# A change to a kernel

A Trainium2 kernel in raw Bass. Each change is traced through the code before it is run; then its result is given, and at the end why.

## The inputs

From the reference program:

~~~python
kernel_name = 'mk_xattn_ffn_d1_seqx_r2_6a9774'
~~~

The reference program's inputs, by name, type and shape:

~~~text
x: float32 [8, 512, 2048]
ctx_4096: float32 [8, 512, 2048]
L0_ffn_gate: float32 [8, 16]
L0_ffn_kernel: float32 [2048, 2048]
L0_ffn_bias: float32 [2048]
L0_ffn_lora_A: float32 [16, 32, 2048]
L0_ffn_lora_B: float32 [16, 2048, 32]
L0_ffn_lora_A_shared: float32 [32, 2048]
L0_ffn_lora_B_shared: float32 [2048, 32]
~~~

## The kernel

This version passes the check below. Parts that the changes do not touch are left out, as marked.

~~~python
from contextlib import ExitStack
import concourse.bass as bass
import numpy as np
from concourse import mybir
FP32 = mybir.dt.float32
FP16 = mybir.dt.float16
F32R = mybir.dt.float32r
U32 = mybir.dt.uint32
ALU = mybir.AluOpType
ACT = mybir.ActivationFunctionType
AXX = mybir.AxisListType.X
P = 128
B, L, D = 8, 512, 2048
TT = L // P
GC = 512
GPB = D // GC
NG = B * GPB
CT = GC // P
HALF = L // 2
TOPK = int(2 * np.log(L))
NT = B * TT
KT = D // P
NL, RANK = 16, 32
EPS = 1e-5
NEG = float(np.float32(-3.0e38))
WSCALE = 2.0 ** 14
TSCALE = 2.0 ** 10
QSCALE = 2.0 ** 9
HSCALE = 1024.0
AXSCALE = 2.0 ** -17
ER, EI, OR, OI = range(4)
TURN = (2, 3, 0, 1)
assert TT == 4 and GPB == 4 and CT == 4 and 8 < TOPK <= 16
def dft_tables():
# ... lines 35 to 37 left out
    odd = 2 * np.pi * n * (2 * f + 1) / L
    alt = (-1.0) ** np.arange(HALF)
    fwd = np.zeros((HALF, 4, P))
    fwd[:, ER], fwd[:, EI], fwd[:, OR], fwd[:, OI] = np.cos(even), -np.sin(even), np.cos(odd), -np.sin(odd)
    fwd_w = fwd * TSCALE
    fwd[:, EI, 0] = alt
    fwd_w[:, EI, 0] = -alt * TSCALE
    inv = np.zeros((P, 4, HALF))
    inv[:, ER], inv[:, EI] = 2 * np.cos(even).T / L, -2 * np.sin(even).T / L
    inv[:, OR], inv[:, OI] = 2 * np.cos(odd).T / L, -2 * np.sin(odd).T / L
    inv[0, ER] = 1.0 / L
    inv[0, EI] = alt / L
    def lay(a, dt):
        return np.ascontiguousarray(a.reshape(2, P, 4, P).transpose(1, 0, 2, 3), dtype=dt)
    high = fwd_w.astype(np.float16).astype(np.float64)
    pair = np.stack([lay(high, np.float16), lay(fwd_w - high, np.float16)], axis=1)
    return lay(fwd, np.float32), pair, np.ascontiguousarray(inv, dtype=np.float32)
def ahead(b, g, k):
    c = (g + k) // GPB
    return (b + c if c else b), (g + k) % GPB
def piece(b, g, h):
    return 2 * GPB * b + 2 * g + h - GPB * B
def later(b, i):
    return not (isinstance(b, int) and b == 0 and i == 0)
def build(nc, x, ctx, gate, w, bias, lora_ab, lora_as, lora_bsT, fwd_tab, inv_tab, eye, nyq_mask, fwd_pair, out):
    x2 = nc.dram_tensor("x2_scratch", [B, L, D + 1024], FP32).ap()[:, :, 0:D]
    ab_first = nc.dram_tensor("ab_first_scratch", [P, 2, 512], FP32).ap()
    b_next = nc.dram_tensor("b_next_scratch", [P, 512], FP32).ap()
    w_pair = nc.dram_tensor("w_pair_scratch", [2, KT, P, D + 1024], FP16).ap()[:, :, :, 0:D]
# ... lines 67 to 72 left out
    with ExitStack() as outer:
        def sb(name, shape, dt=FP32, where=outer):
            return where.enter_context(nc.sbuf_tensor(name, shape, dt))
        def sem(name, where=outer):
            return where.enter_context(nc.semaphore(name))
        ident = sb("ident", [P, P])
        ones = sb("ones", [P, P])
# ... lines 80 to 89 left out
        ps = outer.enter_context(nc.psum_tensor("ps", [P, 8, 512], FP32))
        mid = ExitStack()
        ft = sb("ft", [P, 2, 4, P], FP32, mid)
        fp = sb("fp", [P, 2, 2, 4, P], FP16, mid)
        it = sb("it", [P, 4, HALF], FP32, mid)
        nyq = sb("nyq", [P, 1], FP32, mid)
        xg = sb("xg", [P, 2, TT, GC], FP32, mid)
        cg_at = -(-nc.sbuf_base // 32) * 32
        cg = sb("cg", [P, 2, TT, GC], FP32, mid)
        cgl = nc.alloc_sbuf_tensor_at("cgl", [P, 2, TT, GC], F32R, offset=cg_at)
        vrow = sb("vrow", [P, GC], FP32, mid)
# ... lines 101 to 105 left out
        def load_ctx(sp, b, g):
            sp.dma_start(cg[:, g % 2, :, :], ctx_g[b, :, :, g * GC:(g + 1) * GC]).then_inc(s_c[g % 2], 16)
        def load_x(sp, b, g):
            sp.dma_start(xg[:, g % 2, :, :], x_g[b, :, :, g * GC:(g + 1) * GC]).then_inc(s_x[g % 2], 16)
# ... lines 110 to 112 left out
        def load_v_row(sp, b, g):
            sp.dma_start(vrow[:, :], ctx[b, L - 1, g * GC:(g + 1) * GC].partition_broadcast(P)).then_inc(s_v, 16)
        with ExitStack() as st:
            qa = sb("qa", [P, 2, GC], FP32, st)
            qh = sb("qh", [P, 4, GC], FP16, st)
            fth = sb("fth", [P, 2, 4, P], F32R, st)
            ftl = sb("ftl", [P, 2, 4, P], F32R, st)
            fnh = sb("fnh", [P, 2, 2, P], F32R, st)
            fnl = sb("fnl", [P, 2, 2, P], F32R, st)
            uh = sb("uh", [P, 4, GC], F32R, st)
            xv = sb("xv", [P, TT, GC], FP32, st)
            spe = sb("spe", [P, 2, 2, 3, GC], FP32, st)
            spo = sb("spo", [P, 2, 2, 2, GC], FP32, st)
            mr = sb("mr", [P, 4, GC], FP32, st)
            mi = sb("mi", [P, 4, GC], FP32, st)
            mhr = sb("mhr", [P, 2, GC], FP32, st)
            mhi = sb("mhi", [P, 2, GC], FP32, st)
            cp = sb("cp", [P, 4, GC], FP32, st)
            op = sb("op", [P, 2, 4, GC], FP32, st)
# ... lines 132 to 138 stand in the diff
            zsum = sb("zsum", [P, CT], FP32, st)
            rz = sb("rz", [P, CT], FP32, st)
            xrow = sb("xrow", [P, D], FP32, st)
            wsum = sb("wsum", [P, KT], FP32, st)
            wtop = sb("wtop", [P, 4], FP32, st)
            rsum = sb("rsum", [P, TT], FP32, st)
            nm1 = sb("nm1", [P, TT], FP32, st)
            ssq = sb("ssq", [P, TT], FP32, st)
            eps1 = sb("eps1", [P, 1], FP32, st)
            ve1 = sb("ve1", [P, TT], FP32, st)
            bn1 = sb("bn1", [P, 2 * TT, TT * 6], FP32, st)
            mv1 = sb("mv1", [P, 2 * TT, 2], FP32, st)
            var_eps = sb("var_eps", [P, 2 * TT], FP32, st)
            negmean = sb("negmean", [P, 2 * TT], FP32, st)
            gsc = sb("gsc", [P, 1], FP32, st)
# ... lines 154 to 159 stand in the diff
                       op[:, 0, :, :].rearrange("p a c -> p (a c)"), op[:, 1, :, :].rearrange("p a c -> p (a c)")]
            x_second = [a[:, :, :].rearrange("p a c -> p (a c)") for a in (wd, cp, eo, cr)]
            s_xs = [[sem(f"s_xs{i}{k}", st) for k in range(TT)] for i in range(2)]
            s_gate = sem("s_gate", st)
            s_ab0 = sem("s_ab0", st)
            gate_ok = sem("gate_ok", st)
            half_ok = sem("half_ok", st)
            var_ok = sem("var_ok", st)
            first_ok = sem("first_ok", st)
            top_spec = sem("top_spec", st)
            row_max = sem("row_max", st)
            top_read = sem("top_read", st)
            s_xr = sem("s_xr", st)
            s_st = sem("s_st", st)
# ... lines 174 to 191 left out
            row_sum = sem("row_sum", st)
            row_mean = sem("row_mean", st)
            eps_ok = sem("eps_ok", st)
            cprod = sem("cprod", st)
            cp_sum = sem("cp_sum", st)
            cp_turn = sem("cp_turn", st)
            corr_spec = sem("corr_spec", st)
            corr_out = sem("corr_out", st)
            own = sem("own", st)
            max_ok = sem("max_ok", st)
            nmax_ok = sem("nmax_ok", st)
            top12_ok = sem("top12_ok", st)
            z_ok = sem("z_ok", st)
            rz_ok = sem("rz_ok", st)
# ... lines 206 to 212 stand in the diff
            oprod = sem("oprod", st)
            pair_sum = sem("pair_sum", st)
            op_sum = sem("op_sum", st)
            hi_sum = sem("hi_sum", st)
            out_spec = sem("out_spec", st)
            out_add = sem("out_add", st)
            row_used = sem("row_used", st)
            ve_ok = sem("ve_ok", st)
            rsn_ok = sem("rsn_ok", st)
            s_wx = sem("s_wx", st)
            wx_used = sem("wx_used", st)
            top_ok = sem("top_ok", st)
            topall_ok = sem("topall_ok", st)
            scale_ok = sem("scale_ok", st)
            wch_ok = sem("wch_ok", st)
            wcl_ok = sem("wcl_ok", st)
            with nc.Block() as block:
                @block.sync
                def _(sp):
# ... lines 232 to 241 left out
                    def load_residual(b, g):
                        sp.dma_start(xv[:, :, :], x_g[b, :, :, g * GC:(g + 1) * GC]).then_inc(s_xr, 16)
# ... lines 244 to 258 left out
                    def step(b, g, more, lead, far, last, rows, convert):
                        n = GPB * b + g
                        if far:
                            load_row(*ahead(b, g, 3))
                            load_query(*ahead(b, g, 3))
# ... lines 264 to 267 left out
                        elif rows:
                            sp.wait_ge(row_used, n + 1)
                            nb, nt = ahead(b, g, 1)
# ... lines 271 to 275 left out
                        if not last:
                            load_context(*ahead(b, g, 4))
                        if not convert:
                            sp.wait_ge(wx_used, n + 1)
                            nb, nt = ahead(b, g, 1)
                            sp.dma_start(xrow[:, :], x_g[nb + 2, :, nt, :]).then_inc(s_xrow, 16)
                        if convert:
                            store_weights(b, g, 1)
                            if lead:
                                sp.wait_ge(s_wst, 32 * piece(b, g, 1) + 32)
                                load_weights(*ahead(b, g, 1), 0)
                        sp.wait_ge(out_add, 4 * n + 4)
                        sp.dma_start(x2_g[b, :, :, g * GC:(g + 1) * GC], xv[:, :, :]).then_inc(s_st, 16)
                        if lead:
                            sp.wait_ge(s_st, 16 * n + 16)
                            load_residual(*ahead(b, g, 1))
# ... lines 292 to 297 left out
                    sp.dma_start(fp[:, :, :, :, :], fwd_pair).then_inc(s_tabs, 16)
# ... lines 299 to 301 left out
                    sp.dma_start(ident[:, :], eye).then_inc(s_tabs, 16)
# ... lines 303 to 314 left out
                    with sp.Fori(1, B // 2) as b:
# ... lines 316 to 328 left out
                    sp.wait_ge(s_st, 16 * NG)
# ... lines 330 to 332 left out
                def _(pool):
                    def subtract_row(b, g):
# ... lines 335 to 337 left out
                        row = vrow[:, :].unsqueeze(1).broadcast_to([P, 2, GC])
                        for h in (1, 0):
                            nc.gpsimd.tensor_tensor(cg[:, k, 2 * h:2 * h + 2, :], cg[:, k, 2 * h:2 * h + 2, :], row, ALU.subtract).then_inc(u_sub, 1)
                    def rest_of_u(b, g):
                        m, k = GPB * b + g, g % 2
                        for i, h in enumerate((1, 0)):
# ... lines 344 to 353 left out
                    def rest_of_q(b, g):
                        m, k = GPB * b + g, g % 2
                        pool.wait_ge(q_fold, 2 * m + 2)
                        for h, src in enumerate((qa[:, :, :], xg[:, k, 0:2, :])):
# ... lines 358 to 366 left out
                    def out_sums(b, g):
# ... lines 368 to 370 left out
                        for h, (re, im) in enumerate(((mr, mi), (wd, mr))):
# ... lines 372 to 402 left out
                    def step(b, g, more, lead, far, rows):
                        if more:
                            fold_q(*ahead(b, g, 2))
                        if lead:
                            corr_sums(*ahead(b, g, 1))
                        out_sums(b, g)
                        if far:
                            subtract_row(*ahead(b, g, 3))
                        if rows and g == GPB - 1:
                            next_rows(b)
                        if more:
                            rest_of_q(*ahead(b, g, 2))
                        if far:
                            rest_of_u(*ahead(b, g, 3))
                    nc.gpsimd.memset(half[:, :], -0.5).then_inc(half_ok, 1)
                    nc.gpsimd.memset(eps1[:, :], EPS * QSCALE ** -2).then_inc(eps_ok, 1)
                    nc.gpsimd.memset(ones[:, :], 1.0).then_inc(eps_ok, 1)
# ... lines 420 to 434 left out
                    with pool.Fori(1, B // 2) as b:
                        for g in range(GPB):
                            step(b, g, True, True, True, True)
                    with pool.Fori(B // 2, B - 2) as b:
# ... lines 439 to 445 left out
                def _(act):
                    def normalise(b, g):
                        k = g % 2
                        if g == 0 and later(b, g):
# ... lines 450 to 453 left out
                            nc.scalar.activation(rsb[:, :], rsn[:, :], ACT.Copy).then_inc(cols_ok, 1)
                            nc.scalar.activation(nbb[:, :], nbn[:, :], ACT.Copy).then_inc(cols_ok, 1)
# ... lines 456 to 461 left out
                        for t in range(TT):
                            if first:
                                act.wait_ge(s_xs[0][t], 16)
                            src = x_first[t][:, g * GC:(g + 1) * GC] if first else xg[:, k, t, :]
                            nc.scalar.activation(xg[:, k, t, :], src, ACT.Identity,
                                                 bias=nbb[:, t:t + 1], scale=rsb[:, t:t + 1]).then_inc(q_norm, 1)
                    def high_of_q(b, g):
# ... lines 469 to 471 left out
                        for h, src in enumerate((qa[:, :, :], xg[:, k, 0:2, :])):
                            act.wait_ge(q_fold, 2 * m + h + 1)
                            nc.scalar.activation(qh[:, 2 * h:2 * h + 2, :], src, ACT.Copy).then_inc(q_hi, 1)
                    def high_of_u(b, g):
# ... lines 476 to 478 left out
                        for i, h in enumerate((1, 0)):
                            act.wait_ge(u_sub, 2 * m + i + 1)
                            nc.scalar.activation(uh[:, 2 * h:2 * h + 2, :], cg[:, k, 2 * h:2 * h + 2, :], ACT.Copy).then_inc(u_hi, 1)
                    def turn_row(b, g):
                        m = GPB * b + g
                        act.wait_ge(cp_sum, 2 * m + 2)
                        nc.scalar.activation(cp[0:1, EI, :], cp[0:1, EI, :], ACT.Copy, scale=-1.0).then_inc(cp_turn, 1)
                    def store_spectrum(b, g, which):
# ... lines 487 to 492 left out
                        nc.scalar.activation(spe[:, k, which, 0::2, :], ps[:, even, :].unsqueeze(1).broadcast_to([P, 2, GC]),
                                             ACT.Copy).then_inc(kept, 1)
                        act.wait_ge(spec, 4 * m + 2)
                        nc.scalar.activation(spe[:, k, which, 1, :], ps[:, even + 1, :], ACT.Copy, scale=nyq[:, 0:1]).then_inc(kept, 1)
                        act.wait_ge(kept, 4 * m + 1)
                        nc.scalar.activation(spe[0:1, k, which, 2, :], ps[0:1, even + 1, :], ACT.Copy).then_inc(kept, 1)
# ... lines 499 to 501 left out
                        nc.scalar.activation(spo[:, k, which, :, :], ps[:, odd:odd + 2, :], ACT.Copy, scale=(-1.0, 1.0)[which]).then_inc(kept, 1)
                    def corr_to_sbuf(b, g):
                        m = GPB * b + g
                        if later(b, g):
                            act.wait_ge(w_ready, 4 * m)
                        for j in range(CT):
                            act.wait_ge(corr_spec, 4 * m + j + 1)
                            nc.scalar.activation(eo[:, j, :], ps[:, TURN[j], :], ACT.Copy).then_inc(corr_out, 1)
                    def exponentials(b, g):
                        m = GPB * b + g
                        act.wait_ge(max_ok, m + 1)
                        nc.scalar.activation(nmax[:, :], m16[:, :, 0], ACT.Copy, scale=-1.0 / (QSCALE * TSCALE)).then_inc(nmax_ok, 1)
                        act.wait_ge(nmax_ok, m + 1)
                        for j in range(CT):
                            nc.scalar.activation(ps[:, j, :], cr[:, j, :], ACT.Exp, bias=nmax[:, j:j + 1],
                                                 scale=1.0 / (QSCALE * TSCALE)).then_inc(exp_ok, 1)
                    def sums_of_top(b, g):
                        m = GPB * b + g
                        act.wait_ge(top12_ok, m + 1)
                        for j in range(CT):
                            nc.scalar.activation(m12[:, j, :], m16[:, j, 0:TOPK], ACT.Exp, bias=nmax[:, j:j + 1],
                                                 scale=1.0 / (QSCALE * TSCALE), accum_out=zsum[:, j:j + 1]).then_inc(z_ok, 1)
                    def divide_w(b, g):
                        m = GPB * b + g
                        act.wait_ge(rz_ok, m + 1)
# ... lines 527 to 539 stand in the diff
                            act.wait_ge(s_wst, 32 * m)
                        else:
                            act.wait_ge(scale_ok, 1)
                        act.wait_ge(s_wc, 16 * m + 16)
                        nc.scalar.activation(wch[:, :], wc[:, :], ACT.Copy, scale=w_scale[:, 0:1]).then_inc(wch_ok, 1)
                    def sum_of_weights(b, g):
                        n = GPB * b + g
                        act.wait_ge(s_wx, 16 * n + 16)
                        nc.scalar.activation(xrow[:, :], xrow[:, :], ACT.Abs, accum_out=wsum[:, bass.ds(n, 1)]).then_inc(wx_used, 1)
                    def row_statistics(b, g):
                        n = GPB * b + g
                        if g == 0 and later(b, g):
                            act.wait_ge(rsn_ok, 2 * b)
                        act.wait_ge(s_xrow, 16 * n + 16)
                        nc.scalar.activation(xrow[:, :], xrow[:, :], ACT.Copy, accum_out=rsum[:, g:g + 1]).then_inc(row_sum, 1)
                        act.wait_ge(row_sum, n + 1)
                        nc.scalar.activation(nm1[:, g:g + 1], rsum[:, g:g + 1], ACT.Copy, scale=-1.0 / D).then_inc(row_mean, 1)
                        act.wait_ge(row_mean, n + 1)
                        nc.scalar.activation(xrow[:, :], xrow[:, :], ACT.Square, bias=nm1[:, g:g + 1], accum_out=ssq[:, g:g + 1]).then_inc(row_used, 1)
                        if g == GPB - 1:
                            act.wait_ge(row_used, n + 1)
                            nc.scalar.activation(ve1[:, :], ssq[:, :], ACT.Identity, bias=eps1[:, 0:1], scale=QSCALE ** -2 / D).then_inc(ve_ok, 1)
                    def step(b, g, more, lead, far, rows, convert):
# ... lines 563 to 565 left out
                        if more:
                            high_of_q(*ahead(b, g, 2))
                        if rows:
                            row_statistics(b, g)
                        if lead:
                            turn_row(*ahead(b, g, 1))
                        if far:
                            normalise(*ahead(b, g, 3))
                        if lead:
                            corr_to_sbuf(*ahead(b, g, 1))
                        if convert:
                            weights_high(b, g, 1)
                        if more:
                            store_spectrum(*ahead(b, g, 2), 1)
                            store_spectrum(*ahead(b, g, 2), 0)
                        if lead:
                            exponentials(*ahead(b, g, 1))
                        if far:
                            high_of_u(*ahead(b, g, 3))
                        if lead:
                            sums_of_top(*ahead(b, g, 1))
                            divide_w(*ahead(b, g, 1))
# ... lines 588 to 590 left out
                    nc.scalar.activation(fth[:, :, :, :], ft[:, :, :, :], ACT.Copy).then_inc(tab_hi, 1)
                    nc.scalar.activation(fnh[:, :, :, :], ft[:, :, OR:OI + 1, :], ACT.Copy, scale=-1.0).then_inc(tab_hi, 1)
                    act.wait_ge(tab_lo, 1)
                    nc.scalar.activation(fnl[:, :, :, :], ftl[:, :, OR:OI + 1, :], ACT.Copy, scale=-1.0).then_inc(tab_hi, 1)
                    high_of_u(0, 0)
                    store_spectrum(0, 0, 1)
                    normalise(0, 0)
                    normalise(0, 1)
                    store_spectrum(0, 0, 0)
                    high_of_q(0, 0)
                    high_of_u(0, 1)
                    high_of_q(0, 1)
                    turn_row(0, 0)
                    corr_to_sbuf(0, 0)
                    store_spectrum(0, 1, 1)
                    store_spectrum(0, 1, 0)
                    exponentials(0, 0)
                    sums_of_top(0, 0)
                    divide_w(0, 0)
                    normalise(0, 2)
                    high_of_u(0, 2)
# ... lines 612 to 618 stand in the diff
                        step(B // 2, g, True, True, True, True, True)
                    for g in range(GPB):
                        step(B - 3, g, True, True, True, True, True)
                    for g in range(GPB):
                        step(B - 2, g, True, True, True, False, True)
                    for g in range(GPB):
                        step(B - 1, g, g + 2 < GPB, g + 1 < GPB, g + 3 < GPB, False, True)
                @block.tensor
                def _(pe):
                    def forward_u(kind, k, part, fresh):
                        for r in range(2):
                            row = 2 * part + r
                            if fresh or kind < OR:
                                high, rest = fth[:, r, kind, :], ftl[:, r, kind, :]
                            else:
                                high, rest = fnh[:, r, kind - OR, :], fnl[:, r, kind - OR, :]
                            for i, (tab, val) in enumerate(((high, uh[:, row, :]), (rest, uh[:, row, :]), (high, cgl[:, k, row, :]))):
                                last = nc.tensor.matmul(ps[:, TURN[kind], :], tab, val, start=(fresh and r == 0 and i == 0),
                                                        stop=(r == 1 and i == 2), skip_group_check=not fresh)
                        return last
                    def forward_pair(bank, kind, pair, part):
# ... lines 640 to 645 stand in the diff
                        m, k = GPB * b + g, g % 2
                        pe.wait_ge(u_lo, 2 * m + 1)
                        for i in range(4):
                            if later(b, g):
                                pe.wait_ge(corr_out, 4 * m - 3 + i)
                            forward_u(i, k, 1, True).then_inc(c_spec, 1)
                    def v_spectrum(b, g):
                        m, k = GPB * b + g, g % 2
                        pe.wait_ge(u_lo, 2 * m + 2)
                        for i in range(4):
                            pe.wait_ge(c_out, 4 * m + (1, 3, 4, 4)[i])
                            forward_u(i, k, 0, False).then_inc(a_spec, 1)
                    def q_spectrum(b, g):
                        m, k = GPB * b + g, g % 2
                        pe.wait_ge(q_lo, 2 * m + 2)
                        if later(b, g) and not later(b, g - 1):
                            pe.wait_ge(cprod, 4)
                        for i in range(4):
# ... lines 664 to 692 stand in the diff
                        if not later(b, g):
                            pe.wait_ge(v_out, 4)
                        for j in range(CT):
                            if later(b, g):
                                pe.wait_ge(oprod, 8 * m - (6 if j < 2 else 4))
                            for h in range(2):
                                for i in range(2):
                                    s = 2 * h + i
                                    last = nc.tensor.matmul(ps[:, TURN[j], h * HALF:(h + 1) * HALF], cp[:, s, j * P:(j + 1) * P],
                                                            it[:, s, :], start=(i == 0), stop=(i == 1))
                            last.then_inc(corr_spec, 1)
                    def output(b, g):
                        n = GPB * b + g
                        pe.wait_ge(hi_sum, 2 * n + 2)
                        for t in TURN:
                            pe.wait_ge(op_sum, 6 * n + (4 if t > 1 else 6))
                            for s in range(4):
                                last = nc.tensor.matmul(ps[:, 4 + TURN[t], :], it[:, s, (t % 2) * P:(t % 2 + 1) * P], op[:, t // 2, s, :],
# ... lines 711 to 717 stand in the diff
                        if lead:
                            correlation(*ahead(b, g, 1))
                        if more:
                            c_spectrum(*ahead(b, g, 2))
                            v_spectrum(*ahead(b, g, 2))
                        output(b, g)
                    pe.wait_ge(tab_hi, 3)
                    pe.wait_ge(tab_lo, 1)
                    c_spectrum(0, 0)
                    v_spectrum(0, 0)
                    pe.wait_ge(s_tabs, 48)
                    q_spectrum(0, 0)
                    correlation(0, 0)
                    c_spectrum(0, 1)
# ... lines 732 to 746 left out
                def _(dve):
# ... lines 748 to 762 left out
                    def largest_weight():
                        dve.wait_ge(wx_used, KT)
                        nc.vector.tensor_reduce(wtop[:, 0:1], wsum[:, :], AXX, ALU.max).then_inc(top_ok, 1)
                        dve.wait_ge(top_spec, 1)
                        nc.vector.tensor_reduce(wtop[0:1, 1:2], ps[0:1, 3, 0:P], AXX, ALU.max).then_inc(row_max, 1)
                        dve.wait_ge(topall_ok, 1)
                        nc.vector.tensor_scalar(wtop[:, 2:3], ps[:, 3, P:P + 1], 1e-30, None, ALU.max).then_inc(top_read, 1)
                    def weight_scales():
                        dve.sem_clear(own)
                        dve.wait_ge(top_read, 1)
                        nc.vector.tensor_scalar(wtop[:, 2:3].bitcast(U32), wtop[:, 2:3].bitcast(U32), 0x7F800000, None, ALU.bitwise_and).then_inc(own, 1)
                        dve.wait_ge(own, 1)
                        nc.vector.reciprocal(wtop[:, 3:4], wtop[:, 2:3]).then_inc(own, 1)
                        nc.vector.tensor_scalar(w_back[:, :], wtop[:, 2:3], 1.0 / (16384.0 * HSCALE), None, ALU.mult)
                        dve.wait_ge(own, 2)
                        nc.vector.tensor_scalar(w_scale[:, :], wtop[:, 3:4], 16384.0, None, ALU.mult).then_inc(scale_ok, 1)
# ... lines 779 to 787 left out
                                                           op0=ALU.mult, op1=ALU.add).then_inc(gate_ok, 1)
                    def first_statistics(b):
                        dve.sem_clear(own)
                        for t in range(TT):
                            dve.wait_ge(s_xs[b][t], 16)
                            for c in range(TT):
                                last = nc.vector.bn_stats(bn1[:, TT * b + t, 6 * c:6 * c + 6], (x_first, x_second)[b][t][:, c * 512:(c + 1) * 512])
                            last.then_inc(own, 1)
                        dve.wait_ge(own, TT)
                        for t in range(TT):
                            last = nc.vector.bn_aggr(mv1[:, TT * b + t, :], bn1[:, TT * b + t, :])
                        last.then_inc(own, 1)
                        dve.wait_ge(own, TT + 1)
                        cols = slice(b * TT, (b + 1) * TT)
                        nc.vector.tensor_scalar(negmean[:, cols], mv1[:, cols, 0], -1.0, None, ALU.mult)
# ... lines 803 to 813 stand in the diff
                        split = "p (a r) c -> p a r c"
                        both = ps[:, 0:4, :].rearrange(split, a=2)
                        dve.wait_ge(c_out, 4 * n + 4)
                        if later(b, g):
                            dve.wait_ge(op_sum, 6 * n)
                        dve.wait_ge(w_spec, 8 * n + 4)
                        nc.vector.tensor_tensor(mr[:, :, :].rearrange(split, a=2), both, spe[:, k, :, 0:2, :], ALU.mult).then_inc(oprod, 1)
                        nc.vector.tensor_tensor(mi[:, :, :].rearrange(split, a=2), both, spe[:, k, :, 1:3, :], ALU.mult).then_inc(oprod, 1)
                        nc.vector.tensor_tensor(mhr[:, :, :], ps[:, 0:2, :], spe[:, k, 1, 0:2, :], ALU.mult).then_inc(oprod, 1)
                        nc.vector.tensor_tensor(mhi[:, :, :], ps[:, 0:2, :], spe[:, k, 1, 1:3, :], ALU.mult).then_inc(oprod, 1)
                    def products_odd(b, g, lead):
                        n, k = GPB * b + g, g % 2
                        split = "p (a r) c -> p a r c"
                        both = ps[:, 4:8, :].rearrange(split, a=2)
                        dve.wait_ge(w_spec, 8 * n + 8)
                        nc.vector.tensor_tensor(wd[:, :, :].rearrange(split, a=2), both, spo[:, k, :, :, :], ALU.mult).then_inc(oprod, 1)
                        dve.wait_ge(cp_sum, 2 * n + (4 if lead else 2))
# ... lines 831 to 838 left out
                        nc.vector.tensor_tensor(op[:, 1, OR, :], ps[:, 6, :], cr[:, 0, :], ALU.add).then_inc(hi_sum, 1)
                        dve.wait_ge(oprod, 8 * n + 8)
                        nc.vector.tensor_tensor(op[:, 1, OI, :], ps[:, 7, :], cr[:, 1, :], ALU.subtract).then_inc(hi_sum, 1)
                    def top_lags(b, g, convert, adapter):
# ... lines 843 to 847 left out
                        nc.vector.tensor_tensor(cr[:, :, 0:HALF], eo[:, :, 0:HALF], eo[:, :, HALF:L], ALU.add).then_inc(own, 1)
                        nc.vector.tensor_tensor(cr[:, :, HALF:L], eo[:, :, 0:HALF], eo[:, :, HALF:L], ALU.subtract).then_inc(own, 1)
                        dve.wait_ge(own, 2)
                        for j in range(CT):
                            nc.vector.max(m16[:, j, 0:8], cr[:, j, :]).then_inc(own, 1)
                        for j in range(CT):
                            dve.wait_ge(own, 6 if j == 0 else j + 3)
                            nc.vector.match_replace(eo[:, j, :], m16[:, j, 0:8], cr[:, j, :], NEG).then_inc(max_ok if j == 0 else own, 1)
                        for i, j in enumerate((1, 2, 3, 0)):
                            dve.wait_ge(own, min(7 + i, 9))
                            nc.vector.max(m16[:, j, 8:16], eo[:, j, :]).then_inc(own, 1)
                        dve.wait_ge(own, 13)
                        nc.vector.memset(m16[:, :, TOPK:16], NEG).then_inc(own, 1)
                        dve.wait_ge(own, 14)
                        for j in range(CT):
                            nc.vector.match_replace(eo[:, j, :], m16[:, j, 8:16], eo[:, j, :], NEG).then_inc(top12_ok if j == 0 else own, 1)
                        if convert:
                            weights_rest(*convert, 1)
                        if adapter:
# ... lines 867 to 873 stand in the diff
                            dve.wait_ge(own, max(15, 14 + j))
                            dve.wait_ge(w_scaled, 4 * m + j + 1)
                            nc.vector.scalar_tensor_tensor(out=wd[:, j, :], in0=eo[:, j, :], scalar=NEG, in1=ps[:, j, :],
                                                           op0=ALU.is_le, op1=ALU.mult).then_inc(w_ready, 1)
                    def add_output(b, g):
                        n = GPB * b + g
                        dve.wait_ge(s_xr, 16 * n + 16)
                        for i, t in enumerate(TURN):
                            dve.wait_ge(out_spec, 4 * n + i + 1)
# ... lines 883 to 889 stand in the diff
                            weight_scales()
                        if convert:
                            weights_rest(b, g, 0)
                        products_even(b, g)
# ... lines 894 to 899 stand in the diff
                    dve.wait_ge(tab_hi, 1)
                    nc.vector.tensor_tensor(ftl[:, :, :, :], ft[:, :, :, :], fth[:, :, :, :], ALU.subtract).then_inc(tab_lo, 1)
                    first_statistics(0)
# ... lines 903 to 908 stand in the diff
                        for g in range(GPB):
                            step(b, g, True, False)
                    largest_weight()
                    for g in range(GPB):
                        step(B // 2, g, True, True, g == 0)
                    with dve.Fori(B // 2 + 1, B - 1) as b:
                        for g in range(GPB):
                            step(b, g, True, True)
                    for g in range(GPB):
                        step(B - 1, g, g + 1 < GPB, True)
        mid.close()
        with ExitStack() as st:
            w_hi = sb("w_hi", [P, KT, D], FP16, st)
            w_lo = sb("w_lo", [P, KT, D], FP16, st)
            ab = sb("ab", [P, 3, KT * RANK], FP32, st)
# ... lines 924 to 930 left out
            a_hi = sb("a_hi", [P, KT, 2, RANK], FP16, st)
            a_lo = sb("a_lo", [P, KT, 2, RANK], FP16, st)
            xt = sb("xt", [P, 2, D], FP32, st)
            h = sb("h", [P, D], FP32, st)
            h16 = sb("h16", [P, D // 2], FP16, st)
            h_rest = [h[:, q * D // 2:(q + 1) * D // 2].bitcast(FP16)[:, 0:D // 2] for q in range(2)]
            h_hi = sb("h_hi", [P, 2, KT, P], FP16, st)
            h_lo = sb("h_lo", [P, 2, KT, P], FP16, st)
            b_f = sb("b_f", [4 * RANK, D], FP32, st)
            b_hi = sb("b_hi", [4 * RANK, D], FP16, st)
            b_lo = sb("b_lo", [2 * RANK, D], FP16, st)
# ... lines 942 to 950 left out
            axT = sb("axT", [4 * RANK, P], FP16, st)
# ... lines 952 to 990 left out
            with nc.Block() as block:
                out_t = out.rearrange("b (t p) c -> b p t c", p=P)
                @block.sync
                def _(sp):
# ... lines 995 to 1017 left out
                    def load_last(b):
                        sp.dma_start(vl[:, :], ctx[b, L - 1, :].partition_broadcast(P)).then_inc(s_vl, 16)
# ... lines 1020 to 1026 left out
                    for c in range(4):
                        cols = slice(c * 512, (c + 1) * 512)
                        for part in range(2):
                            ks = slice(part * KT // 2, (part + 1) * KT // 2)
                            for a, dst in enumerate((w_hi, w_lo)):
                                sp.dma_start(dst[:, ks, cols], w_pair[a, ks, :, cols].rearrange("k p o -> p k o")).then_inc(s_w[2 * c + part], 16)
# ... lines 1033 to 1035 left out
                    def step(b, t, more, gated):
# ... lines 1037 to 1041 left out
                        if more:
                            sp.wait_ge(s_out[t % 2], 16 * (2 * b + t // 2 + 1))
                            load(*ahead(b, t, 2))
# ... lines 1045 to 1049 left out
                    with sp.Fori(1, B - 1) as b:
# ... lines 1051 to 1057 left out
                def _(pool):
# ... lines 1059 to 1071 left out
                    with pool.Fori(1, B) as b:
# ... lines 1073 to 1075 left out
                def _(act):
                    def normalise(b, t):
# ... lines 1078 to 1083 left out
                        nc.scalar.activation(h[:, :], xt[:, k, :], ACT.Identity, bias=nb2[:, 0:1], scale=rs2[:, 0:1]).then_inc(h_ok, 1)
                    def high_of_h(b, t):
# ... lines 1086 to 1089 left out
                        for q in range(2):
                            if q or later(b, t):
                                act.wait_ge(s_hh, 32 * n + 16 * q)
                            nc.scalar.activation(h16[:, :], h[:, q * D // 2:(q + 1) * D // 2], ACT.Copy).then_inc(hi_ok, 1)
# ... lines 1094 to 1097 left out
                    def high_of_ax(b, t):
# ... lines 1099 to 1102 left out
                        nc.scalar.activation(axT[:, :], ps[:, 5, 0:P], ACT.Copy).then_inc(axt_hi, 1)
                    def high_of_ab(b):
# ... lines 1105 to 1107 left out
                        nc.scalar.activation(a_hi[:, :, :, :].rearrange("p k s r -> p s k r"), a_f, ACT.Copy,
                                             scale=a_scale[:, 0:1]).then_inc(ab_hi, 1)
# ... lines 1110 to 1112 left out
                        nc.scalar.activation(b_hi[:, :], b_f[:, :], ACT.Copy, scale=b_scale[:, 0:1]).then_inc(ab_hi, 1)
                    def step(b, t, more):
                        high_of_ax(b, t)
                        if more:
                            normalise(*ahead(b, t, 1))
                            if t == TT - 1:
                                high_of_ab(b + 1)
                            high_of_h(*ahead(b, t, 1))
# ... lines 1121 to 1132 left out
                def _(pe):
                    def adapter_in(b, t):
# ... lines 1135 to 1142 left out
                        dst = ps[:, 4, 0:2 * RANK]
                        for i in range(KT):
                            high, rest = (a[:, i, :, :].rearrange("p s r -> p (s r)") for a in (a_hi, a_lo))
                            nc.tensor.matmul(dst, h_hi[:, k, i, :], high, start=(i == 0), stop=False)
                            nc.tensor.matmul(dst, h_hi[:, k, i, :], rest, start=False, stop=False)
                            last = nc.tensor.matmul(dst, h_lo[:, k, i, :], high, start=False, stop=(i == KT - 1))
                        last.then_inc(ax_spec, 1)
                    def bounds(b, bank, col):
                        pe.wait_ge(mx_ok, b + 1)
                        nc.tensor.matmul(ps[:, bank, col:col + 4], ones[:, :], mx[:, :], start=True, stop=True).then_inc(sc_spec, 1)
                    def chunk(b, t, c, gated):
# ... lines 1154 to 1159 left out
                        for i in range(KT):
# ... lines 1161 to 1164 left out
                            last = nc.tensor.matmul(ps[:, c, :], h_lo[:, k, i, :], w_hi[:, i, cols], start=False, stop=(i == KT - 1))
                            if c == 0 and i == KT // 2:
# ... lines 1167 to 1169 left out
                                nc.tensor.transpose(ps[:, 5, 0:P], ax[:, :, :].rearrange("p s r -> p (s r)"), ident[:, :]).then_inc(axt_spec, 1)
                        last.then_inc(y_spec, 1)
# ... lines 1172 to 1182 left out
                    def step(b, t, more, gated):
                        nxt = ahead(b, t, 1)
# ... lines 1185 to 1201 left out
                def _(dve):
                    def statistics(b, t):
# ... lines 1204 to 1206 left out
                        for c in range(4):
                            last = nc.vector.bn_stats(bn2[:, c, :], xt[:, k, c * 512:(c + 1) * 512])
                        last.then_inc(own2, 1)
# ... lines 1210 to 1235 left out
                    def rest_of_ab(b):
                        dve.wait_ge(ab_hi, 2 * b + 1)
                        for s in range(2):
                            last = nc.vector.scalar_tensor_tensor(out=a_lo[:, :, s, :], in0=a_f[:, s], scalar=a_scale[:, 0:1],
                                                                  in1=a_hi[:, :, s, :], op0=ALU.mult, op1=ALU.subtract)
                        last.then_inc(ab_lo, 8)
# ... lines 1242 to 1272 left out
                    def gated_part(b, t, part):
                        first = 6 * t + 3 * part
# ... lines 1275 to 1278 left out
                    def read_bound(b):
                        col, bank = (2 * P, 5) if later(b, 0) else (0, 0)
                        dve.wait_ge(sc_spec, b + 1)
                        nc.vector.tensor_reduce(bound[:, :], ps[:, bank, col:col + 4].rearrange("p (a s) -> p a s", s=2), AXX, ALU.add).then_inc(sc_read, 1)
# ... lines 1283 to 1297 left out
                    def step(b, t, more, gated):
                        n, nxt = TT * b + t, ahead(b, t, 1)
# ... lines 1300 to 1340 left out
                    with dve.Fori(1, B - 1) as b:
# ... lines 1342 to 1345 left out
def kernel(x, ctx_4096, L0_ffn_gate, L0_ffn_kernel, L0_ffn_bias, L0_ffn_lora_A, L0_ffn_lora_B,
# ... lines 1347 to 1350 left out
    nyq_mask = np.ones((P, 1), np.float32)
# ... lines 1352 to 1370 left out
    args = [nc.dram_tensor(name, a.shape, mybir.dt.from_np(a.dtype), kind="ExternalInput").ap() for name, a in arrays.items()]
    args.append(nc.dram_tensor("out", (B, L, D), FP32, kind="ExternalOutput").ap())
# ... lines 1373 to 1375 left out
~~~

## The check

Each version is built for the chip and then run in the instruction-level simulator with its race detector on. The run must end, and the outputs must be finite and agree with the reference within bounds. A version can fail by a data race, a semaphore race, a deadlock, NaN or inf, wrong values, a read of memory that it has not written, or a refusal by the build. The simulator fills memory that was never written with NaN and refuses most reads of bytes that still belong to an earlier tile.

## Change 1, to the kernel above

~~~diff
--- before.py
+++ after.py
@@ -132,7 +132,7 @@
             eo = sb("eo", [P, CT, L], FP32, st)
             cr = sb("cr", [P, CT, L], FP32, st)
             wd = sb("wd", [P, CT, L], FP32, st)
-            wt = sb("wt", [P, 2, 4, GC], FP16, st)
+            wt = sb("wt", [P, 2, CT, 4, P], FP16, st)
             m16 = sb("m16", [P, CT, 16], FP32, st)
             m12 = sb("m12", [P, CT, TOPK], FP32, st)
             nmax = sb("nmax", [P, CT], FP32, st)
@@ -154,6 +154,7 @@
             wc = sb("wc", [P, D // 2], FP32, st)
             wch = sb("wch", [P, D // 2], FP16, st)
             ql = [xg[:, k, 2:4, :].rearrange("p t c -> p (t c)").bitcast(FP16).rearrange("p (t c) -> p t c", c=GC) for k in range(2)]
+            w16 = [mi[:, 2 * k:2 * k + 2, :].rearrange("p a c -> p (a c)").bitcast(FP16).rearrange("p (j c) -> p j c", c=L) for k in range(2)]
             wcl = wc[:, :].bitcast(FP16)[:, 0:D // 2]
             ab_sum = ft[:, :, :, :].rearrange("p k s f -> p (k s f)")
             x_first = [mr[:, :, :].rearrange("p a c -> p (a c)"), mi[:, :, :].rearrange("p a c -> p (a c)"),
@@ -206,7 +207,7 @@
             exp_ok = sem("exp_ok", st)
             w_scaled = sem("w_scaled", st)
             w_ready = sem("w_ready", st)
-            wt_spec = sem("wt_spec", st)
+            s_wt = [[sem(f"s_wt{a}{k}", st) for k in range(2)] for a in range(2)]
             wt_hi = sem("wt_hi", st)
             wt_lo = sem("wt_lo", st)
             w_spec = sem("w_spec", st)
@@ -527,13 +528,22 @@
                         for j in range(CT):
                             act.wait_ge(exp_ok, 4 * m + j + 1)
                             nc.scalar.activation(ps[:, j, :], ps[:, j, :], ACT.Copy, scale=rz[:, j:j + 1]).then_inc(w_scaled, 1)
+                    def weights_turned(a, k):
+                        act.dma_start_transpose(wt[:, a, 2 * k:2 * k + 2, :, :].rearrange("p j l c -> p (j l) c"),
+                                                w16[a][:, 2 * k:2 * k + 2, :].rearrange("p j l -> p (j l)")).then_inc(s_wt[a][k], 16)
                     def transposed_out(b, g):
                         n = GPB * b + g
+                        for j in range(CT):
+                            act.wait_ge(w_ready, 4 * n + j + 1)
+                            nc.scalar.activation(w16[0][:, j, :], wd[:, j, :], ACT.Copy, scale=WSCALE).then_inc(wt_hi, 1)
                         if later(b, g):
                             act.wait_ge(w_spec, 8 * n)
-                        for k in range(4):
-                            act.wait_ge(wt_spec, 4 * n + k + 1)
-                            nc.scalar.activation(wt[:, 0, k, :], ps[:, k, :], ACT.Copy, scale=WSCALE).then_inc(wt_hi, 1)
+                        for k in range(2):
+                            act.wait_ge(wt_hi, 4 * n + 2 * k + 2)
+                            weights_turned(0, k)
+                        for k in range(2):
+                            act.wait_ge(wt_lo, 4 * n + 2 * k + 2)
+                            weights_turned(1, k)
                     def weights_high(b, g, h):
                         m = piece(b, g, h)
                         if not (isinstance(m, int) and m == 0):
@@ -612,7 +622,7 @@
                     act.wait_ge(eps_ok, 2)
                     for g in range(GPB):
                         step(0, g, True, True, True, True, False)
-                    with act.Fori(1, B // 2) as b:
+                    for b in range(1, B // 2):
                         for g in range(GPB):
                             step(b, g, True, True, True, True, False)
                     for g in range(GPB):
@@ -640,6 +650,13 @@
                         for k in range(2):
                             for i, (tab, val) in enumerate(((0, 0), (1, 0), (0, 1))):
                                 last = nc.tensor.matmul(ps[:, bank, :], fp[:, tab, k, kind, :], pair[val][:, 2 * part + k, :],
+                                                        start=(k == 0 and i == 0), stop=(k == 1 and i == 2))
+                        return last
+                    def forward_w(bank, kind, part):
+                        dst = ps[:, bank, :].rearrange("p (j c) -> p j c", c=P)
+                        for k in range(2):
+                            for i, (tab, val) in enumerate(((0, 0), (1, 0), (0, 1))):
+                                last = nc.tensor.matmul(dst, fp[:, tab, k, kind, :], wt[:, val, :, 2 * part + k, :],
                                                         start=(k == 0 and i == 0), stop=(k == 1 and i == 2))
                         return last
                     def c_spectrum(b, g):
@@ -664,29 +681,25 @@
                             if later(b, g) and later(b, g - 1):
                                 pe.wait_ge(out_add, 4 * m - 7 + i)
                             forward_pair(4 + i, i, (qh, ql[k]), i // 2).then_inc(q_spec, 1)
-                    def transpose_w(b, g, scale):
+                    def bound_of_w():
+                        pe.wait_ge(w_ready, 4 * (NG // 2) + 4)
+                        pe.wait_ge(top_ok, 1)
+                        nc.tensor.transpose(ps[0:1, 3, 0:P], wtop[:, 0:1], ident[:, :]).then_inc(top_spec, 1)
+                        pe.wait_ge(row_max, 1)
+                        nc.tensor.matmul(ps[:, 3, P:P + 1], ones[0:1, :], wtop[0:1, 1:2], start=True, stop=True).then_inc(topall_ok, 1)
+                        pe.wait_ge(top_read, 1)
+                    def weight_spectra(b, g, lead):
                         n = GPB * b + g
                         pe.wait_ge(w_ready, 4 * n + 4)
-                        if scale:
-                            pe.wait_ge(top_ok, 1)
-                            nc.tensor.transpose(ps[0:1, 3, 0:P], wtop[:, 0:1], ident[:, :]).then_inc(top_spec, 1)
-                        for k in range(4):
-                            if scale and k == 3:
-                                pe.wait_ge(row_max, 1)
-                                nc.tensor.matmul(ps[:, 3, P:P + 1], ones[0:1, :], wtop[0:1, 1:2], start=True, stop=True).then_inc(topall_ok, 1)
-                                pe.wait_ge(top_read, 1)
-                            for j in range(CT):
-                                last = nc.tensor.transpose(ps[:, k, j * P:(j + 1) * P], wd[:, j, k * P:(k + 1) * P], ident[:, :])
-                            last.then_inc(wt_spec, 1)
-                    def weight_spectra(b, g, lead):
-                        n = GPB * b + g
-                        pe.wait_ge(wt_lo, 4 * n + 4)
+                        for a in range(2):
+                            for k in range(2):
+                                pe.wait_ge(s_wt[a][k], 16 * n + 16)
                         for i in range(4):
-                            forward_pair(i, (ER, EI)[i % 2], (wt[:, 0], wt[:, 1]), i // 2).then_inc(w_spec, 1)
+                            forward_w(i, (ER, EI)[i % 2], i // 2).then_inc(w_spec, 1)
                         if lead:
                             pe.wait_ge(cprod, 4 * n + 8)
                         for i in range(4):
-                            forward_pair(4 + i, (OR, OI)[i % 2], (wt[:, 0], wt[:, 1]), i // 2).then_inc(w_spec, 1)
+                            forward_w(4 + i, (OR, OI)[i % 2], i // 2).then_inc(w_spec, 1)
                     def correlation(b, g):
                         m = GPB * b + g
                         pe.wait_ge(cp_turn, m + 1)
@@ -711,7 +724,8 @@
                                                         start=(s == 0), stop=(s == 3))
                             last.then_inc(out_spec, 1)
                     def step(b, g, more, lead, scale=False):
-                        transpose_w(b, g, scale)
+                        if scale:
+                            bound_of_w()
                         if lead:
                             q_spectrum(*ahead(b, g, 1))
                         weight_spectra(b, g, lead)
@@ -803,11 +817,9 @@
                         nc.vector.tensor_scalar(var_eps[:, cols], mv1[:, cols, 1], EPS, QSCALE ** -2, ALU.add, ALU.mult).then_inc(var_ok, 1)
                     def w_rest(b, g):
                         n = GPB * b + g
-                        if later(b, g):
-                            dve.wait_ge(w_spec, 8 * n)
-                        for k in range(4):
-                            dve.wait_ge(wt_hi, 4 * n + k + 1)
-                            nc.vector.scalar_tensor_tensor(out=wt[:, 1, k, :], in0=ps[:, k, :], scalar=WSCALE, in1=wt[:, 0, k, :],
+                        for j in range(CT):
+                            dve.wait_ge(wt_hi, 4 * n + j + 1)
+                            nc.vector.scalar_tensor_tensor(out=w16[1][:, j, :], in0=wd[:, j, :], scalar=WSCALE, in1=w16[0][:, j, :],
                                                            op0=ALU.mult, op1=ALU.subtract).then_inc(wt_lo, 1)
                     def products_even(b, g):
                         n, k = GPB * b + g, g % 2
@@ -867,7 +879,6 @@
                             add_adapter(*adapter)
                         dve.wait_ge(z_ok, 4 * m + 4)
                         if later(b, g):
-                            dve.wait_ge(wt_spec, 4 * m)
                             dve.wait_ge(op_sum, 6 * m - 1)
                         nc.vector.reciprocal(rz[:, :], zsum[:, :]).then_inc(rz_ok, 1)
                         for j in range(CT):
@@ -883,7 +894,6 @@
                             nc.vector.scalar_tensor_tensor(out=xv[:, t, :], in0=ps[:, 4 + i, :], scalar=1.0 / (WSCALE * TSCALE),
                                                            in1=xv[:, t, :], op0=ALU.mult, op1=ALU.add).then_inc(out_add, 1)
                     def step(b, g, lead, convert, first=False):
-                        w_rest(b, g)
                         if lead:
                             corr_products(*ahead(b, g, 1))
                         if first:
@@ -894,6 +904,7 @@
                         products_odd(b, g, lead)
                         if lead:
                             top_lags(*ahead(b, g, 1), (b, g) if convert else None, None if convert else (b, g))
+                            w_rest(*ahead(b, g, 1))
                         elif convert:
                             weights_rest(b, g, 1)
                         add_output(b, g)
@@ -903,6 +914,7 @@
                     first_statistics(1)
                     corr_products(0, 0)
                     top_lags(0, 0, None, None)
+                    w_rest(0, 0)
                     for g in range(GPB):
                         step(0, g, True, False)
                     with dve.Fori(1, B // 2) as b:
~~~

### Trace

1. Hunks in order.
- `wt` becomes [P,2,CT,4,P] FP16, the same 8192 bytes a partition.
- `w16[k]` is an FP16 [P,4,512] view of `mi[:, 2k:2k+2, :]`.
- `wt_spec` goes; four DMA semaphores `s_wt[a][k]` come.
- ScalarE `transposed_out` writes `w16[0]` from `wd` and issues four `dma_start_transpose` into `wt`.
- ScalarE's `Fori(1, B // 2)` becomes a Python loop.
- TensorE gets `forward_w`; `transpose_w` becomes `bound_of_w`; `weight_spectra` waits on `w_ready` and `s_wt`.
- VectorE `w_rest` reads `wd` and `w16[0]`, writes `w16[1]`, loses its `w_spec` wait.
- `top_lags` loses `wt_spec >= 4m`.
- `w_rest` moves behind `top_lags` of the next group, with `w_rest(0, 0)` in the prologue.

2. Shapes and legality. Two rows of `mi` hold 4096 bytes, 2048 FP16, that is 4 by 512. Each transpose reads [128,1024] FP16 and writes [128,8,128] at byte offsets 0, 2048, 4096 and 6144 of `wt`. The Trainium skill, "DMA: Bandwidth & Descriptors", asks for HWDGE, a 2-byte dtype, an SBUF destination, partitions in multiples of 16 and 32-byte alignment; ScalarE as issuer and these offsets meet it, the base alignment of `wt` not being printed. `dst` in `forward_w` covers 4 × 128 = 512 columns of one bank. Whether this block issues any other DMA transpose cannot be told from the printed lines; these four share one stream.

3. Values. `wt[p,a,j,l,c] = w16[a][c,j,l*128+p]`. The old `wt[p,0,k,j*128+c]` held `wd[c,j,k*128+p]` times `WSCALE`. `wt[:, val, :, 2 * part + k, :]` picks lag block `l = 2*part+k` and streams columns in (j, c) order, which is the old operand.

4. Counts and progress. `wt_hi` and `wt_lo` rise by 4 a group; each `s_wt` rises by 16. For n = 0 TensorE waits 16, for n = 5 it waits 96, for n = 31 it waits 512. The transposes of group n+1 follow `act.wait_ge(w_spec, 8 * n)` at 8n+8, which follows TensorE's wait on `s_wt` for n, so no semaphore has two DMAs in flight and no `wt` overwrite meets a matmul. The call of `transposed_out` is in lines 563 to 565, left out. At the head of ScalarE's step n it waits `w_ready` 4n+1..4n+4 from `top_lags(n)`, then `wt_lo` 4n+2 and 4n+4 from `w_rest(n)`, which needs only `wt_hi`. `w_spec >= 8n` is already met, because VectorE passed `dve.wait_ge(w_spec, 8 * n + 8)` in `products_odd(n-1)`. ScalarE now stalls until `w_rest(n)`, but VectorE reaches it needing only ScalarE's step n-1 (`z_ok`, `w_scaled`). No cycle appears; `w_rest` runs 1 + 31 = 32 times.

5. `bound_of_w`. n = 16 in step (4, 0) gives `w_ready >= 68`, the old value. The waits on `top_ok`, `row_max` and `top_read` keep their order, and bank 3 is next written in `weight_spectra`, after `top_read`.

6. Does the new `w16[0]` write hit `mi` while a reader is still on it? In the prologue `x_first[1]` is `mi`, read by `normalise(0, g)` when `first`; the condition is left out, but for `normalise(0, 0)` and `normalise(0, 1)` these reads come first on ScalarE, with its waits on `q_fold` in `high_of_q(0, 0)` and `high_of_q(0, 1)` between them and the write. `normalise(0, 3)` falls in step 0 after `transposed_out(0, 0)`; if `first` held there it would read overwritten bytes. `products_even(0)` writes `mr` and `mi` in the passing code with waits `c_out`, `w_spec` only, and `w_spec` does not follow `normalise(0, 3)`; so `first` holding for g = 3 would already be unordered, which points to it not holding. In the loop GpSimd's `out_sums` reads `(mr, mi), (wd, mr)`. `top_lags(m)` waits `op_sum >= 6m - 1` before raising `w_ready`: five of the six sums of group m-1. The pair `(mr, mi)` has h = 0 and comes first, and TensorE's `op_sum >= 6n + 4` fits early sums being complete. `act.wait_ge(w_ready, 4 * n + j + 1)` therefore follows those reads of `mi`; the body of `out_sums` is left out.

7. Do `corr_products` and the transposes collide on `mi`? VectorE's step n begins with `corr_products(n+1)`, right after `w_rest(n)` and `add_output(n-1)`, while the transposes of group n may still be reading `w16`. Its body is not printed. `cprod` rises 4 a group, and `eo`, `mhr`, `mhi`, `wd`, `cr` and `op` are among the other candidates for its products. In the old order it ran after `w_rest(n)`, with `wd` free only by `wt_spec` through `wt_hi`, and with `mr`, `mi` free by `op_sum`. In the new order it still follows `w_rest(n)`, hence `wt_hi >= 4n+4`, so all reads of `wd` by ScalarE are complete. No printed line shows it waiting on `s_wt` or `w_spec`, and no printed line shows where it writes.

8. What the printed lines show of `corr_products`' targets. `products_even` writes `mr`, `mi`, `mhr`, `mhi` with no wait on `cp_sum`, although `corr_products(n+1)` ran just before and GpSimd's `corr_sums(n+1)` reads its products. `products_odd` waits `cp_sum >= 2n + 4` only after its write of `wd`, ahead of further writes. So the products GpSimd reads for `cp_sum` lie neither in `mi` nor in `wd`; the collision of step 7 is not supported. `products_even(n)` writes `mi` after `dve.wait_ge(w_spec, 8 * n + 4)`, which follows the `s_wt` waits: the transposes have finished reading.

9. `wd` on VectorE. `w_rest(n)` reads `wd[:, j]` after `wt_hi >= 4n+j+1`, which follows `w_ready >= 4n+j+1`: the write is ordered. `products_odd(n)` overwrites `wd` after `w_spec >= 8n+8`, behind `s_wt`, `wt_lo`, `wt_hi`. `w_rest(n)` writes `mi[2:4]` behind the same `op_sum` wait as step 6, and behind `products_even(n-1)`'s write through GpSimd's sums.

10. Removed waits. `wt_spec >= 4m` guarded `wd` against TensorE's transposes, which are gone. `w_spec >= 8n` in `w_rest` guarded `wt[:, 1]`, now written by DMA behind ScalarE's same wait. Banks 0..3 were handed to `weight_spectra(n)` by `wt_lo`; the last readers are now the `is_le` products of `top_lags(n)` on `ps[:, j, :]`, covered by `pe.wait_ge(w_ready, 4 * n + 4)`. ScalarE's `divide_w(n)` precedes them by `w_scaled`. Banks 4..7 keep `cprod >= 4n+8`; for n = 31, without `lead`, `add_output(30)` reads banks 4..7 and now comes after `w_rest(31)`, where before it came ahead of it.

11. Following that. Old: `w_rest(31)` opened step 31 after `add_output(30)`, so `wt_lo >= 128` put TensorE behind those reads in VectorE's queue. New: `weight_spectra(7, 3, False)` waits `w_ready >= 128` and `s_wt >= 512`, both raised from `top_lags(31)` and `w_rest(31)`, before `add_output(30)`. `q_spectrum`, which holds the `out_add` wait, is skipped without `lead`, and so is the `cprod` wait. TensorE's step 30 ends with `output(30)`, four `out_spec` increments; `add_output(30)` then reads `ps[:, 4 + i, :]`. `forward_w(4 + i, ...)` writes those banks with no wait on `out_add` and none that implies it: ScalarE's transposes wait only `wt_hi`, `wt_lo`, `w_spec >= 248`. For n < 31, `cprod >= 4n+8` comes from `corr_products(n+1)`, behind `add_output(n-1)`.

12. Weighing. Steps 2 to 9 close, some on omitted lines, and the build of an SBUF-source transpose carries a small risk. Step 11 leaves TensorE's writes to banks 4..7 in the last group unordered against VectorE's reads in `add_output(30)`, missing on every schedule. The Trainium skill, "PSUM — Partial Sum Buffer", counts such a pair as a bank collision. The forecast is a data race.

Verdict before the run: it fails with a data race (chance of passing: 12 in 100).

### Result

The version failed with a data race.

~~~text
PsumBankConflict: PSUM bank conflict (core 0): PE WRITE(ps) and the earlier DVE READ(ps) both use PSUM bank 4, partitions 0-31, and nothing orders them: the earlier instruction is DVE instruction #1615 and engine PE is only synchronized with DVE instructions through #1614.
Prior Instruction I-13195 : DVE TensorScalarPtr wait:S[out_spec]>=121 out=[dt.float32@xv_set+1024:[[2048, 128], [1, 512]]] in=[dt.float32@ps_set+2048:[[4096, 128], [1, 512]], 0.00000005960464477539063, dt.float32@xv_set+1024:[[2048, 128], [1, 512]]] op0=AluOpType.mult reverse0=False op1=AluOpType.add reverse1=False apply_transpose=False is_tensor_scalar_addr=False is_scalar_tensor_tensor=True is_tensor_tensor_scan=False negate_second_output=False  update:S[out_add]++1
Current Instruction I-10795 :  PE Matmult out=[dt.float32@ps_set+2048:[[4096, 128], [1, 512]]] in=[dt.float16@wt_set:[[4096, 128], [512, 4], [1, 128]], dt.float16@fp_set+256:[[2048, 128], [1, 128]]] start_tensor_calc=True stop_tensor_calc=False tile_size=(128, 128) tile_position=(0, 0) 
~~~

## Trying a fix

Step 11 found it: `out_spec`>=121 marks VectorE's `add_output(30)` at i = 0, reading bank 4, and the TensorE Matmult is `forward_w(4, ...)` of group 31. Without `lead`, `weight_spectra` needs its own wait for `out_add` 4 * 31 = 124, before its first write to banks 4 to 7.

~~~diff
--- before.py
+++ after.py
@@ -699,4 +699,6 @@
                         if lead:
                             pe.wait_ge(cprod, 4 * n + 8)
+                        else:
+                            pe.wait_ge(out_add, 4 * n)
                         for i in range(4):
                             forward_w(4 + i, (OR, OI)[i % 2], i // 2).then_inc(w_spec, 1)
~~~

`add_output(30)` brings `out_add` to 124 after its fourth read, so the wait covers banks 4 to 7. It needs only `out_spec` of group 30, already issued by TensorE, and the residual load, so no cycle appears. Groups below 31 keep `cprod`, which follows `add_output(n-1)`. The remaining risk is a second fault in the last group, in left-out lines or at the block's end, and it looks small. Chance of passing: 88 in 100.

The patched version passed the check.

The run confirms that waiting for 124 removes the reported race; the patched version was not run on a chip. The patch cures the fault and keeps the change. It gives up little: bank 4 waits for all four reads, where `4 * n - 3 + i` inside the loop would order each bank. "It needs only `out_spec`" is false: `add_output(30)` also stands behind `top_lags(31)` and `w_rest(31)` in VectorE's queue.

## Why change 1 failed

Where another engine reads a PSUM bank, the same quadrant of it may be rewritten only behind the last read of the old data. In the passing kernel `pe.wait_ge(wt_lo, 4 * n + 4)` gave that order, because `w_rest(31)` opened step 31, behind `add_output(30)`.

A chip would be exposed too (not run): the Trainium skill, "PSUM — Partial Sum Buffer", says such an overlap raises a collision error and mostly gives the reader wrong data; a matmul landing first would overwrite unread output.

The trace in hindsight. Steps 10 and 11 decided it, naming the reported pair; 128, 512 and 248 recount correctly.

Steps 4, 6, 7 and 8 rested on left-out lines: the call of `transposed_out`, the `first` condition, the bodies of `out_sums` and `corr_products`. That TensorE runs group 31 without `lead`, on which step 11 and the patch rest, also stands in left-out lines; the report and the patched run agree with it. The patched version adds one wait and passes, which settles those doubts for the simulator only, and shows that the SBUF-source transpose builds.

To carry over. When a producer is moved earlier in an engine's queue, list the instructions it now precedes and check every consumer whose wait on it also covered them. Check the last trip separately, where waits under flags such as `lead` are skipped.
